# A change to a kernel

A Trainium2 kernel in Tile for eight cores. Each change is traced through the code before it is run; then its result is given, and at the end why.

## The reference

~~~python
import numpy as np
import jax
import jax.numpy as jnp
def _softmax(x, axis=-1):
    return jax.nn.softmax(x, axis=axis)
def _gelu(x):
    return jax.nn.gelu(x, approximate=True)
def _silu(x):
    return jax.nn.silu(x)
def _sigmoid(x):
    return jax.nn.sigmoid(x)
def _layernorm(x, axis=-1, eps=1e-05):
    m = jnp.mean(x, axis=axis, keepdims=True)
    v = jnp.var(x, axis=axis, keepdims=True)
    return (x - m) / jnp.sqrt(v + eps)
def _scatter_add(tgt, idx, src, axis=0):
    return tgt.at[idx].add(src)
def _segment_sum(src, seg, n):
    return jax.ops.segment_sum(src, seg, n)
kernel_name = 'mk_sandwich_d1_jaxref_r4_fad10a'
def setup_float32(seed: int=0):
    np.random.seed(seed)
    _w = jnp.asarray
    def _L0_attn_setup():
        import jax, jax.numpy as jnp
        import numpy as np
        N_EMBD = 256
        N_HEAD = 16
        HEAD_DIM = N_EMBD // N_HEAD
        LATENT_DIM = N_EMBD // 2
        B, T = (4, 512)
        key = jax.random.key(0)
        ks = jax.random.split(key, 5)
        def init(k, fan_in, fan_out):
            bound = 1.0 / np.sqrt(fan_in)
            return jax.random.uniform(k, (fan_in, fan_out), jnp.float32, -bound, bound)
        return {'x': jax.random.normal(ks[0], (B, T, N_EMBD), jnp.float32), 'Wc_down': init(ks[1], N_EMBD, LATENT_DIM), 'Wq_up': init(ks[2], LATENT_DIM, N_EMBD), 'Wkv_up': init(ks[3], LATENT_DIM, 2 * HEAD_DIM), 'Wc_proj': init(ks[4], N_EMBD, N_EMBD)}
    _L0_attn_in = _L0_attn_setup()
    def _L0_ffn_setup():
        import jax, jax.numpy as jnp
        import numpy as np
        E = 8
        D = 256
        F = 1024
        S, B = (512, 2)
        LN_EPS = 1e-05
        def _moe_forward(input_features, centroids, ln_g, ln_b, W1, b1, W2, b2):
            s, b, d = input_features.shape
            x = jnp.swapaxes(input_features, 0, 1).reshape(-1, d)
            logits = x.astype(jnp.float32) @ centroids.astype(jnp.float32).T
            assign = jnp.argmax(logits, axis=-1)
            onehot = jax.nn.one_hot(assign, E, dtype=x.dtype)
            disp = jnp.einsum('te,td->etd', onehot, x)
            mu = disp.mean(-1, keepdims=True)
            var = disp.var(-1, keepdims=True)
            xn = (disp - mu) * jax.lax.rsqrt(var + LN_EPS)
            xn = xn * ln_g[:, None, :] + ln_b[:, None, :]
            h = jax.nn.relu(jnp.einsum('etd,edf->etf', xn, W1) + b1[:, None, :])
            y = jnp.einsum('etf,efd->etd', h, W2) + b2[:, None, :]
            y = disp + y
            out = jnp.einsum('te,etd->td', onehot, y)
            return jnp.swapaxes(out.reshape(b, s, d), 0, 1)
        key = jax.random.key(0)
        ks = jax.random.split(key, 8)
        scale_in = 1.0 / np.sqrt(D)
        scale_ff = 1.0 / np.sqrt(F)
        return {'input_features': jax.random.normal(ks[0], (S, B, D), dtype=jnp.float32), 'centroids': jax.random.normal(ks[1], (E, D), dtype=jnp.float32) * scale_in, 'ln_g': jnp.ones((E, D), dtype=jnp.float32), 'ln_b': jnp.zeros((E, D), dtype=jnp.float32), 'W1': jax.random.normal(ks[2], (E, D, F), dtype=jnp.float32) * scale_in, 'b1': jax.random.normal(ks[3], (E, F), dtype=jnp.float32) * 0.01, 'W2': jax.random.normal(ks[4], (E, F, D), dtype=jnp.float32) * scale_ff, 'b2': jax.random.normal(ks[5], (E, D), dtype=jnp.float32) * 0.01}
    _L0_ffn_in = _L0_ffn_setup()
    _d = {'L0_attn_x': _L0_attn_in['x'], 'L0_attn_Wc_down': _L0_attn_in['Wc_down'], 'L0_attn_Wq_up': _L0_attn_in['Wq_up'], 'L0_attn_Wkv_up': _L0_attn_in['Wkv_up'], 'L0_attn_Wc_proj': _L0_attn_in['Wc_proj'], 'L0_ffn_centroids': _L0_ffn_in['centroids'], 'L0_ffn_ln_g': _L0_ffn_in['ln_g'], 'L0_ffn_ln_b': _L0_ffn_in['ln_b'], 'L0_ffn_W1': _L0_ffn_in['W1'], 'L0_ffn_b1': _L0_ffn_in['b1'], 'L0_ffn_W2': _L0_ffn_in['W2'], 'L0_ffn_b2': _L0_ffn_in['b2']}
    _x0 = _d['L0_attn_x']
    _d['L0_attn_x'] = jax.random.normal(jax.random.fold_in(jax.random.key(0), 1), (4, 1024, 256), dtype=_x0.dtype)
    del _x0
    return _d
def reference_float32(L0_attn_x, L0_attn_Wc_down, L0_attn_Wq_up, L0_attn_Wkv_up, L0_attn_Wc_proj, L0_ffn_centroids, L0_ffn_ln_g, L0_ffn_ln_b, L0_ffn_W1, L0_ffn_b1, L0_ffn_W2, L0_ffn_b2):
    def _L0_attn_ref(x, Wc_down, Wq_up, Wkv_up, Wc_proj):
        import jax, jax.numpy as jnp
        import numpy as np
        N_EMBD = 256
        N_HEAD = 16
        HEAD_DIM = N_EMBD // N_HEAD
        LATENT_DIM = N_EMBD // 2
        B, T = (4, 512)
        Bsz, Tlen, C = x.shape
        latent = x @ Wc_down
        q = (latent @ Wq_up).reshape(Bsz, Tlen, N_HEAD, HEAD_DIM)
        kv = latent @ Wkv_up
        k, v = (kv[..., :HEAD_DIM], kv[..., HEAD_DIM:])
        scale = 1.0 / np.sqrt(HEAD_DIM)
        att = jnp.einsum('bthd,bsd->bhts', q, k) * scale
        causal = jnp.tril(jnp.ones((Tlen, Tlen), dtype=bool))
        att = jnp.where(causal[None, None], att, -jnp.inf)
        att = jax.nn.softmax(att, axis=-1)
        y = jnp.einsum('bhts,bsd->bthd', att, v).reshape(Bsz, Tlen, C)
        return y @ Wc_proj
    def _L0_ffn_ref(input_features, centroids, ln_g, ln_b, W1, b1, W2, b2):
        import jax, jax.numpy as jnp
        import numpy as np
        E = 8
        D = 256
        F = 1024
        S, B = (512, 2)
        LN_EPS = 1e-05
        def _moe_forward(input_features, centroids, ln_g, ln_b, W1, b1, W2, b2):
            s, b, d = input_features.shape
            x = jnp.swapaxes(input_features, 0, 1).reshape(-1, d)
            logits = x.astype(jnp.float32) @ centroids.astype(jnp.float32).T
            assign = jnp.argmax(logits, axis=-1)
            onehot = jax.nn.one_hot(assign, E, dtype=x.dtype)
            disp = jnp.einsum('te,td->etd', onehot, x)
            mu = disp.mean(-1, keepdims=True)
            var = disp.var(-1, keepdims=True)
            xn = (disp - mu) * jax.lax.rsqrt(var + LN_EPS)
            xn = xn * ln_g[:, None, :] + ln_b[:, None, :]
            h = jax.nn.relu(jnp.einsum('etd,edf->etf', xn, W1) + b1[:, None, :])
            y = jnp.einsum('etf,efd->etd', h, W2) + b2[:, None, :]
            y = disp + y
            out = jnp.einsum('te,etd->td', onehot, y)
            return jnp.swapaxes(out.reshape(b, s, d), 0, 1)
        return _moe_forward(input_features, centroids, ln_g, ln_b, W1, b1, W2, b2)
    x = L0_attn_x
    x = x + _layernorm(_L0_attn_ref(_layernorm(x, axis=-1), L0_attn_Wc_down, L0_attn_Wq_up, L0_attn_Wkv_up, L0_attn_Wc_proj), axis=-1)
    x = x + _layernorm(_L0_ffn_ref(_layernorm(x, axis=-1), L0_ffn_centroids, L0_ffn_ln_g, L0_ffn_ln_b, L0_ffn_W1, L0_ffn_b1, L0_ffn_W2, L0_ffn_b2), axis=-1)
    return x
_drawn_inputs = setup_float32
def setup_float32(seed=0):
    import zlib
    import numpy as np
    out = dict(_drawn_inputs(seed))
    spreads = {'L0_ffn_ln_g': (1.0, 0.2), 'L0_ffn_ln_b': (0.0, 0.311)}
    factors = {'L0_ffn_b1': 22.597, 'L0_ffn_b2': 8.0}
    for name, (base, spread) in spreads.items():
        noise = np.random.default_rng([zlib.crc32(name.encode()), seed]).standard_normal(out[name].shape)
        drawn = base * np.exp(spread * noise) if base else spread * noise
        out[name] = jnp.asarray(drawn.astype(out[name].dtype))
    for name, factor in factors.items():
        out[name] = (out[name] * factor).astype(out[name].dtype)
    return out
def setup_inputs():
    return {k: jnp.asarray(v).astype(jnp.bfloat16) for k, v in setup_float32(0).items()}
def reference(**inputs):
    out = reference_float32(**{k: v.astype(jnp.float32) for k, v in inputs.items()})
    return jax.tree.map(lambda v: v.astype(jnp.bfloat16), out)
~~~

## The kernel

This version passes the check below. Parts that the changes do not touch are left out, as marked.

~~~python
import contextlib
import ml_dtypes
import numpy as np
from concourse import mybir
import concourse.bass as bass
from concourse.libnrt import ArmIdentity
from concourse.kernels.custom_comms.operand import get_peer_info
dt = mybir.dt
AF = mybir.ActivationFunctionType
ALU = mybir.AluOpType
ET = mybir.EngineType
AX = mybir.AxisListType
F32, F16, BF = dt.float32, dt.float16, dt.bfloat16
EPS = 1e-5
GROUPS = [[0, 1], [2, 3]]
CAP = 64
NOV = 3
RANGE2 = 256.0
HIGH = 100000
AHEAD = 2
def input_shard_spec():
    return {"L0_attn_x": (("core_a", "core_b"), None, None)}
def _tables():
    p = np.arange(128)
    ident = np.eye(128)
    upper = (p[:, None] < p[None, :]).astype(np.float64)
    ones = np.ones((128, 128))
    iota = np.tile(np.arange(896)[None], (128, 1))
# ... lines 29 to 37 left out
    const_d = np.tile((512 - 64 - 64 * np.arange(8))[None], (128, 1))
    t16 = np.concatenate([ident, upper, ones, iota, blocks, cols, const_d, p[:, None], perm, blocks2], 1).astype(np.float16)
    offs = {}
    o = 0
# ... lines 42 to 44 left out
    tok = np.array([2 * (i % 64) + i // 64 for i in range(128)])
    mask = np.stack([(tok[:, None] <= 2 * np.arange(64)[None] + a) for a in range(2)]).astype(np.float16) * np.float16(65504)
    col = np.arange(-768, 1024)
    tok2 = 128 * (col // 128) + tok[col % 128]
    mask2 = np.stack([np.where(tok2[None] <= 2 * p[:, None] + a, 0.0, -1e30) for a in range(2)]).astype(ml_dtypes.bfloat16)
    return t16, offs, mask, mask2
def kernel(tc, ins, outs):
# ... lines 52 to 58 left out
    with contextlib.ExitStack() as es:
        cst = es.enter_context(tc.tile_pool(name="cst", bufs=1))
        wk = es.enter_context(tc.tile_pool(name="wk", bufs=2))
        pp = es.enter_context(tc.tile_pool(name="pp", bufs=13))
        ps_s = es.enter_context(tc.tile_pool(name="ps_s", bufs=2, space=bass.MemoryType.PSUM))
        ps_v = es.enter_context(tc.tile_pool(name="ps_v", bufs=1, space=bass.MemoryType.PSUM))
        ps_w = es.enter_context(tc.tile_pool(name="ps_w", bufs=2, space=bass.MemoryType.PSUM))
        pro_es = contextlib.ExitStack()
        pro = pro_es.enter_context(tc.tile_pool(name="pro", bufs=1))
        def psum_v(dtype=F32):
            return ps_v.tile([128, 1024 if dtype == F32 else 2048], dtype, name="v", tag="v")
        PVs = [None, None]
        def psum_s():
            return ps_s.tile([128, 2, 512], F32, name="s", tag="s")
        def psum_w(dtype=F32):
            return ps_w.tile([128, 512 if dtype == F32 else 1024], dtype, name="w", tag="w")
        xt = pro.tile([128, 4, 2, 256], BF, name="xt")
        def load_x(j, eng):
            eng.dma_start(out=xt[:, j], in_=x[0, 256 * j:256 * j + 256, :].rearrange("(p s) d -> p s d", s=2))
        T16 = cst.tile([128, t16.shape[1]], F16, name="T16")
        wc = cst.tile([128, 2, 128], BF, name="wc")
        wq = cst.tile([128, 256], BF, name="wq")
        wkv = cst.tile([128, 32], BF, name="wkv")
# ... lines 82 to 92 left out
        mask = cst.tile([128, 64], F16, name="mask")
        xo = cst.tile([128, 4, 256], BF, name="xo")
        mask2 = pro.tile([128, 1792], BF, name="mask2")
        wp = cst.tile([128, 2, 256], BF, name="wp")
        cen = cst.tile([8, 256], BF, name="cen")
        lng = cst.tile([128, 256], BF, name="lng")
        lnb = cst.tile([128, 256], BF, name="lnb")
        b2 = cst.tile([128, 256], BF, name="b2")
        b1 = cst.tile([128, 1024], BF, name="b1")
        W1 = cst.tile([128, 8, 2, 1024], BF, name="W1")
        W2 = cst.tile([128, 8, 8, 256], BF, name="W2")
        mhalf = cst.tile([128, 8], F32, name="mhalf")
        nc.gpsimd.memset(mhalf[:], -0.5)
        eps = cst.tile([128, 2], F32, name="eps")
        nc.gpsimd.memset(eps[:, 0:1], EPS)
        nc.gpsimd.memset(eps[:, 1:2], EPS * EPS)
        wqp = cst.tile([128, 16, 32], BF, name="wqp")
        wkp = cst.tile([128, 4, 32], BF, name="wkp")
        v_sb = cst.tile([128, 8, 32], F16, name="v_sb")
        def zero(t):
            nc.gpsimd.memset(t.bitcast(dt.uint32), 0)
# ... lines 114 to 132 left out
        def tab(n, rows=128):
            o, w = offs[n]
            return T16[0:rows, o:o + w]
        ident, upper, ones = tab("ident"), tab("upper"), tab("ones")
        xn = pro.tile([128, 4, 2, 256], F16, name="xn")
        xnT = pro.tile([128, 2, 4, 256], F16, name="xnT")
        latT = pro.tile([128, 4, 256], F16, name="latT")
        kT = cst.tile([128, 1024], F16, name="kT")
        qT = cst.tile([128, 4, 512], F16, name="qT")
        kTz = cst.tile([128, 4, 1024], F16, name="kTz")
        sqk = pro.tile([32, 1024], BF, name="sqk")
        sqq = pro.tile([128, 4, 512], BF, name="sqq")
        mv1 = cst.tile([128, 4, 2, 2], F32, name="mv1")
        rs1 = cst.tile([128, 4, 2], F32, name="rs1")
        latv = latT[:].rearrange("l j t -> l (j t)").rearrange("l (b c) -> l b c", c=128)
        def rsqrt(dst, src, on_act):
            if on_act:
                nc.scalar.activation(dst, src, AF.Ln)
                nc.scalar.activation(dst, dst, AF.Exp, scale=-0.5)
            else:
                n = src.shape[-1]
                nc.gpsimd.tensor_tensor(out=dst, in0=src, in1=mhalf[:, 0:n], op=ALU.pow)
        def rsqrt_var(dst, var, on_act):
            if on_act:
                nc.scalar.activation(dst, var, AF.Ln, bias=eps[:, 0:1])
                nc.scalar.activation(dst, dst, AF.Exp, scale=-0.5)
            else:
                nc.vector.tensor_scalar(dst, var, EPS, None, op0=ALU.add)
                rsqrt(dst, dst, False)
        def copy(dst, src, on_act):
            if on_act:
                nc.scalar.copy(out=dst, in_=src)
            else:
                nc.vector.tensor_copy(out=dst, in_=src)
        def pro_stats(j, on_act):
            st = wk.tile([128, 2, 6], F32, name="st")
            for s in range(2):
                nc.vector.bn_stats(out=st[:, s], in_=xt[:, j, s])
            for s in range(2):
                nc.vector.bn_aggr(out=mv1[:, j, s], in_=st[:, s])
            nc.vector.tensor_scalar(rs1[:, j], mv1[:, j, :, 1], EPS, None, op0=ALU.add)
            rsqrt(rs1[:, j], rs1[:, j], on_act)
        def pro_norm(j):
            for s in range(2):
                nc.vector.tensor_scalar(xn[:, j, s], xt[:, j, s], mv1[:, j, s, 0:1], rs1[:, j, s:s + 1], op0=ALU.subtract, op1=ALU.mult)
        def pro_xT(j, act):
            pT = psum_w(F16)
            for k in range(2):
                for s in range(2):
                    nc.tensor.transpose(pT[:, (2 * k + s) * 128:(2 * k + s) * 128 + 128], xn[:, j, s, 128 * k:128 * k + 128], ident)
            for k in range(2):
                src = pT[:, 256 * k:256 * k + 256].rearrange("p (s h c) -> p h s c", s=2, h=2)
                dst = xnT[:, k, j].rearrange("p (h s c) -> p h s c", h=2, s=2)
                copy(dst, src, act and k == 0)
        def pro_lat(j, act):
            pl = psum_w()
            for k in range(2):
                nc.tensor.matmul(pl[:, 0:256], wc[:, k], xnT[:, k, j], start=(k == 0), stop=(k == 1))
            copy(latT[:, j], pl[:, 0:256], act)
        def pro_kv(j, act):
            pk = psum_w()
            nc.tensor.matmul(pk[:, 0:256], wkp[:].rearrange("p r c -> p (r c)"), latT[:, j], start=True, stop=True)
            for h in range(2):
                nc.tensor.matmul(pk[:, 256 + 16 * h:272 + 16 * h], latT[:, j, 128 * h:128 * h + 128], wkv[:, 16:32], start=True, stop=True)
            nc.vector.tensor_scalar(kT[:, 256 * j:256 * j + 256], pk[:, 0:256], kbias[:], None, op0=ALU.add)
            copy(v_sb[:, 2 * j:2 * j + 2, 1:17], pk[:, 256:288].rearrange("p (h c) -> p h c", h=2), act)
        def pro_q(jj, hg, act):
            pq = psum_w()
            for i in range(2):
                g = 2 * hg + i
                nc.tensor.matmul(pq[:, 256 * i:256 * i + 256], wqp[:, 4 * g:4 * g + 4].rearrange("p h c -> p (h c)"),
                                 latv[:, 4 * jj:4 * jj + 4, bass.ds(par * 64, 64)], start=True, stop=True)
            copy(qT[:, 2 * hg:2 * hg + 2, 256 * jj:256 * jj + 256], pq[:, 0:512].rearrange("p (g c) -> p g c", g=2), act)
        def padded_keys():
            zero(kTz[:].rearrange("p r t -> p (r t)"))
            for r in range(4):
                nc.gpsimd.tensor_copy(out=kTz[32 * r:32 * r + 32, r], in_=kT[32 * r:32 * r + 32])
        def squares_k():
            nc.vector.tensor_tensor(out=sqk[:], in0=kT[0:32], in1=kT[0:32], op=ALU.mult)
        def squares_q(jj):
            nc.vector.tensor_tensor(out=sqq[:, :, 256 * jj:256 * jj + 256], in0=qT[:, :, 256 * jj:256 * jj + 256], in1=qT[:, :, 256 * jj:256 * jj + 256], op=ALU.mult)
        def chunks(grp):
            q0, w = 128 * grp[0], 128 * len(grp)
            for kb in range(2 * grp[-1] + 2):
                c0 = max(q0, 64 * kb)
                n = q0 + w - c0
                gpc = 2 if n > 128 else 4
                for g0 in range(0, 4, gpc):
                    for rp in range(2):
                        yield kb, c0, n, gpc, g0, rp
        def score_exp(P, ch, padded=False):
            kb, c0, n, gpc, g0, rp = ch
# ... lines 225 to 236 left out
        def newP():
            return pp.tile([128, 2, 512], F16, name="P", tag="P")
        def diag_mask(P, ch):
            kb, c0, n, gpc, g0, rp = ch
            if c0 == 64 * kb:
                pview = P[:, :, 0:gpc * n].rearrange("p r (g c) -> p r g c", g=gpc)
                nc.vector.tensor_tensor(out=pview[:, :, :, 0:64], in0=pview[:, :, :, 0:64],
                                        in1=mask[:].unsqueeze(1).unsqueeze(1).to_broadcast([128, 2, gpc, 64]), op=ALU.min)
        def add_values(pair, grp):
            q0 = 128 * grp[0]
            kb, c0, n, gpc, g0, _ = pair[0][1]
            gi_ = GROUPS.index(grp)
            if PVs[gi_] is None:
                PVs[gi_] = psum_v()[:].rearrange("p (g c) -> p g c", g=4)
            PV = PVs[gi_]
            for gi in range(0, gpc, 2):
                g = g0 + gi
                for rp in range(2):
                    for ri in range(2):
                        r = 2 * rp + ri
                        nc.tensor.matmul(PV[32 * r:32 * r + 32, g:g + 2, c0 - q0:c0 - q0 + n], v_sb[:, kb],
                                         pair[rp][0][:, ri, gi * n:(gi + 2) * n].rearrange("p (g c) -> p g c", g=2),
                                         start=(kb == 0), stop=(kb == 2 * grp[-1] + 1), skip_group_check=True)
        cT = cst.tile([128, 2, 8], BF, name="cT")
        gT = cst.tile([128, 2, 8], F32, name="gT")
        bT = cst.tile([128, 2, 8], F32, name="bT")
        def small_tables():
            pc = psum_w(BF)
            for k in range(2):
                for i, src in enumerate((cen, lng, lnb)):
                    nc.tensor.transpose(pc[:, 16 * i + 8 * k:16 * i + 8 * k + 8], src[0:8, 128 * k:128 * k + 128], identb[:])
            for i, dst in enumerate((cT, gT, bT)):
                nc.vector.tensor_copy(out=dst[:], in_=pc[:, 16 * i:16 * i + 16].rearrange("p (k e) -> p k e", k=2))
        def pairs(grp):
            chs = list(chunks(grp))
            return [(chs[i], chs[i + 1]) for i in range(0, len(chs), 2)]
        for j in range(2):
            pro_stats(j, True)
        pro_norm(0)
        pro_norm(1)
        kbias = cst.tile([128, 1], F32, name="kbias")
        nc.vector.tensor_reduce(out=kbias[:], in_=ident.rearrange("p (r c) -> p r c", r=4)[:, :, 16:17].rearrange("p r c -> p (r c)"), axis=AX.X, op=ALU.add)
        sel32 = cst.tile([128, 1], F32, name="sel32")
        nc.vector.tensor_reduce(out=sel32[:], in_=ident.rearrange("p (r c) -> p r c", r=4)[:, :, 0:16], axis=AX.XY, op=ALU.add)
        sel = cst.tile([128, 1], BF, name="sel")
        nc.vector.tensor_copy(out=sel[:], in_=sel32[:])
        ident32 = cst.tile([128, 128], F32, name="ident32")
        nc.gpsimd.tensor_copy(out=ident32[:], in_=ident)
        identb = cst.tile([8, 8], BF, name="identb")
# ... lines 286 to 305 left out
        A, B = GROUPS
        pairsA, pairsB = pairs(A), pairs(B)
        def scored(pair, padded=False):
            res = []
            for ch in pair:
                P = newP()
                score_exp(P, ch, padded)
                diag_mask(P, ch)
                res.append((P, ch))
            return tuple(res)
        def attend(todo, grp):
            prev = None
            for pair in todo:
                cur = scored(pair)
                if prev:
                    add_values(prev, grp)
                prev = cur
            return prev
# ... lines 324 to 338 left out
        nm = wk.tile([128, 2], F32, name="nm")
# ... lines 340 to 344 left out
        nmr = wk.tile([1, 2], F32, name="nmr")
        nc.vector.tensor_reduce(out=nmr[:], in_=pnt[0:1, 0:256].rearrange("p (a b) -> p a b", a=2), axis=AX.X, op=ALU.max)
        safe = cst.tile([1, 1], dt.int32, name="safe")
        nc.vector.tensor_scalar(safe[:], nmr[:, 0:1], nmr[:, 1:2], RANGE2, op0=ALU.mult, op1=ALU.is_le)
        ok = nc.values_load(safe[0:1, 0:1], engines=[ET.PE, ET.Activation, ET.DVE, ET.Pool, ET.SP], min_val=0, max_val=1)
        with tc.If(ok == 0, preferred_fallthrough_block=False):
            nc.sync.dma_start(out=mask2[:], in_=d_mask2[bass.ds(par, 1)].rearrange("o p c -> (o p) c"))
            with tc.For_i(0, 4) as j:
                mrow = wk.tile([128, 4, 128], F16, name="mrow", bufs=1)
                nc.vector.memset(mrow[:], 0.0)
                mq = wk.tile([128, 4, 128], F16, name="mq", bufs=1)
                nc.vector.tensor_copy(out=mq[:], in_=qT[:, :, bass.ds(j * 128, 128)])
                mm = wk.tile([128, 1024], BF, name="mm", bufs=1)
# ... lines 358 to 377 left out
        late = es.enter_context(tc.tile_pool(name="late", bufs=1))
# ... lines 379 to 382 left out
        WxA = late.tile([128, NOV, 4, 1024], BF, name="Wx")
        c32 = cst.tile([128, 6], F32, name="c32")
        tail = [False]
        flip = [0]
        wn = [0]
        spare = []
        def evac(dst, src, relu=False, dve=False):
            flip[0] ^= 1
            if tail[0] and not dve:
                if relu:
                    nc.scalar.activation(dst, src, AF.Relu)
                else:
                    nc.scalar.copy(out=dst, in_=src)
            elif relu:
                nc.vector.tensor_scalar(dst, src, 0.0, None, op0=ALU.max)
            else:
                nc.vector.tensor_copy(out=dst, in_=src)
        def work():
            wn[0] += 1
            if tail[0] and wn[0] % 3:
                if not spare:
                    sa, sb = psum_s(), psum_s()
                    spare.extend([sa[:, 0], sb[:, 0], sa[:, 1], sb[:, 1]])
                return spare.pop(0)
            return psum_w()
        nsl = 512 + CAP * NOV
        ne = CAP * NOV
        V = [{}, {}]
        def front(gi_, grp):
            nt = len(grp)
            PV = PVs[gi_]
            small = psum_v if tail[0] else psum_w
            G = f"g{gi_}"
            if gi_:
                Wx = [[pp.tile([128, 1024], BF, name="P", tag="P") for _ in range(4)] for _ in range(NOV)]
            else:
                Wx = [[WxA[:, b, i] for i in range(4)] for b in range(NOV)]
            t_sb = cst.tile([128, nt, 256], F32, name="t_" + G)
            xln = cst.tile([128, nt, 256], F16, name="xln_" + G)
            xn4 = cst.tile([128, nt, 256], F16, name="xn4_" + G)
            OH = cst.tile([128, nt, 8], F16, name="OH_" + G)
            cc = cst.tile([128, nt], F32, name="cc_" + G)
            idx = cst.tile([128, nt], F32, name="idx_" + G)
            yu = wk.tile([128, 4, 256], F16, name="yu", bufs=1)
            for hb in range(2):
                if tail[0] and hb == 0:
                    nc.scalar.mul(out=yu[:, 0:2], in_=PV[:, 0:2], mul=1.0 / 256)
                else:
                    nc.vector.tensor_scalar(yu[:, 2 * hb:2 * hb + 2], PV[:, 2 * hb:2 * hb + 2], 1.0 / 256, None, op0=ALU.mult)
            yield
            pu = small(F16)
            for t in range(nt):
                for g in range(4):
                    nc.tensor.transpose(pu[:, 512 * t + 128 * g:512 * t + 128 * g + 128], yu[:, g, 128 * t:128 * t + 128], ident)
            puv = pu[:, 0:512 * nt].rearrange("p (t h c) -> p t h c", t=nt, c=32)
            rden = wk.tile([128, nt, 16], F32, name="rden", bufs=1)
            nc.vector.reciprocal(rden[:], puv[:, :, :, 0])
            y = wk.tile([128, nt, 16, 16], F16, name="y", bufs=1)
            nc.vector.tensor_tensor(out=y[:], in0=puv[:, :, :, 1:17], in1=rden[:].unsqueeze(3).to_broadcast([128, nt, 16, 16]), op=ALU.mult)
            yield
            yield
            py = small(F16)
            for t in range(nt):
                for k in range(2):
                    o = 128 * (2 * t + k)
                    nc.tensor.transpose(py[:, o:o + 128], y[:, t, 8 * k:8 * k + 8].rearrange("p h d -> p (h d)"), ident)
            yT = wk.tile([128, 2 * nt, 128], F16, name="yT", bufs=1)
            evac(yT[:], py[:, 0:256 * nt].rearrange("p (a c) -> p a c", c=128))
            yield
            pr = small()
            st2 = wk.tile([128, nt, 6], F32, name="st2")
            mv2 = wk.tile([128, nt, 2], F32, name="mv2")
            rs2 = wk.tile([128, nt], F32, name="rs2")
# ... lines 456 to 461 left out
            rsqrt_var(rs2[:], mv2[:, :, 1], True)
            yield
            yield
            st3 = wk.tile([128, nt, 6], F32, name="st3")
            mv3 = wk.tile([128, nt, 2], F32, name="mv3")
            rs3 = wk.tile([128, 2, nt], F32, name="rs3")
            for t, j in enumerate(grp):
                nc.vector.scalar_tensor_tensor(t_sb[:, t], pr[:, 256 * t:256 * t + 256], rs2[:, t:t + 1], xo[:, j], op0=ALU.mult, op1=ALU.add)
                nc.vector.bn_stats(out=st3[:, t], in_=t_sb[:, t])
# ... lines 471 to 475 left out
            nc.scalar.activation(rs3f, rs3f, AF.Exp, scale=-0.5)
            yield
            yield
            for t in range(nt):
                nc.vector.tensor_scalar(xln[:, t], t_sb[:, t], mv3[:, t, 0:1], rs3[:, 0, t:t + 1], op0=ALU.subtract, op1=ALU.mult)
            for t in range(nt):
                nc.gpsimd.tensor_scalar(xn4[:, t], t_sb[:, t], mv3[:, t, 0:1], rs3[:, 1, t:t + 1], op0=ALU.subtract, op1=ALU.mult)
            yield
            px = small(F16)
            for t in range(nt):
# ... lines 486 to 488 left out
            xT = wk.tile([128, 4, 128], F16, name="xT", bufs=1)
            evac(xT[:], px[:, 0:512].rearrange("p (a c) -> p a c", a=4))
            yield
            plg = small()
            for t in range(nt):
                for k in range(2):
                    nc.tensor.matmul(plg[:, 8 * t:8 * t + 8], xT[:, 2 * t + k], cT[:, k], start=(k == 0), stop=(k == 1))
            lg = wk.tile([128, nt, 8], F32, name="lg")
            nc.vector.tensor_copy(out=lg[:], in_=plg[:, 0:8 * nt].rearrange("p (t e) -> p t e", e=8))
            ix = wk.tile([128, nt, 8], dt.uint32, name="ix")
            mx = wk.tile([128, nt, 8], F32, name="mx")
# ... lines 500 to 504 left out
            for t in range(nt):
                nc.vector.tensor_scalar(OH[:, t], tab("iota")[:, 0:8], idx[:, t:t + 1], None, op0=ALU.is_equal)
            yield
            yield
            prk = small()
            for t in range(nt):
                for t2 in range(t):
                    nc.tensor.matmul(prk[:, 8 * t:8 * t + 8], ones, OH[:, t2], start=(t2 == 0), stop=False)
                nc.tensor.matmul(prk[:, 8 * t:8 * t + 8], upper, OH[:, t], start=(t == 0), stop=True)
            for t in range(nt):
                nc.tensor.matmul(prk[:, 8 * nt:8 * nt + 8], ones, OH[:, t], start=(t == 0), stop=(t == nt - 1))
            slot = cst.tile([128, nt], F32, name="slot_" + G)
            rk = wk.tile([128, 2, nt], F32, name="rk")
            tmp = wk.tile([128, nt, 8], F32, name="tmp")
            nc.vector.tensor_tensor(out=tmp[:], in0=OH[:], in1=prk[:, 0:8 * nt].rearrange("p (t e) -> p t e", e=8), op=ALU.mult)
            nc.vector.tensor_reduce(out=rk[:, 0], in_=tmp[:], axis=AX.X, op=ALU.add)
            slot1 = cst.tile([128, nt], F32, name="slot1_" + G)
            far = wk.tile([128, nt], F32, name="far")
            nc.vector.scalar_tensor_tensor(slot1[:], idx[:], float(CAP), rk[:, 0], op0=ALU.mult, op1=ALU.add)
            nc.vector.tensor_scalar(far[:], rk[:, 0], float(CAP), 4096.0, op0=ALU.is_ge, op1=ALU.mult)
            nc.vector.tensor_tensor(out=slot1[:], in0=slot1[:], in1=far[:], op=ALU.add)
            Pm = late.tile([128, nt, nsl], F16, name="Pm", bufs=2)
            for t in range(nt):
                nc.vector.tensor_scalar(Pm[:, t, 0:512], tab("iota")[:, 0:512], slot1[:, t:t + 1], None, op0=ALU.is_equal)
            cnt = wk.tile([128, 8], F32, name="cnt")
            nc.vector.tensor_copy(out=cnt[:], in_=prk[:, 8 * nt:8 * nt + 8])
            novf = wk.tile([128, 8], F32, name="novf")
            nc.vector.tensor_scalar(novf[:], cnt[:], float(CAP), None, op0=ALU.is_gt)
            for k in range(2, NOV + 1):
                nc.vector.scalar_tensor_tensor(novf[:], cnt[:], float(CAP * k), novf[:], op0=ALU.is_gt, op1=ALU.add)
            incl = wk.tile([128, 8], F32, name="incl")
            nc.vector.tensor_tensor_scan(incl[:], ones[:, 0:8], novf[:], 0.0, op0=ALU.mult, op1=ALU.add)
            exi = cst.tile([1, 8], dt.int32, name="exi_" + G)
            exc = wk.tile([128, NOV, 8], F32, name="exc")
            exf = cst.tile([128, NOV], F32, name="exf_" + G)
            nc.vector.tensor_tensor(out=exc[:], in0=incl[:].unsqueeze(1).to_broadcast([128, NOV, 8]),
                                    in1=tab("iota")[:, 0:NOV].unsqueeze(2).to_broadcast([128, NOV, 8]), op=ALU.is_le)
            nc.vector.tensor_reduce(out=exf[:], in_=exc[:], axis=AX.X, op=ALU.add)
            nc.vector.tensor_scalar(exf[:], exf[:], 7.0, None, op0=ALU.min)
            nc.vector.tensor_copy(out=exi[:, 0:NOV], in_=exf[0:1])
            nc.vector.tensor_copy(out=exi[:, NOV:NOV + 1], in_=incl[0:1, 7:8])
            for k in range(NOV):
                ex = nc.sync.value_load(exi[0:1, k:k + 1], min_val=0, max_val=7)
                for i in range(2):
                    nc.sync.dma_start(out=Wx[k][i][:, :], in_=ins["L0_ffn_W1"][bass.ds(ex, 1), 128 * i:128 * i + 128].rearrange("o p f -> p (o f)"))
                for i in range(2):
                    nc.sync.dma_start(out=Wx[k][2 + i][:, :].rearrange("p (k d) -> p k d", k=4),
                                      in_=ins["L0_ffn_W2"][bass.ds(ex, 1), 512 * i:512 * i + 512].rearrange("o (k p) d -> p (o k) d", p=128))
            V[gi_].update(locals())
            dd = wk.tile([128, 8], F32, name="dd")
            nc.vector.tensor_tensor(out=dd[:], in0=incl[:], in1=novf[:], op=ALU.subtract)
            nc.vector.scalar_tensor_tensor(dd[:], dd[:], float(CAP), tab("const_d"), op0=ALU.mult, op1=ALU.add)
            tmp2 = wk.tile([128, nt, 8], F32, name="tmp2")
            nc.vector.tensor_tensor(out=tmp2[:], in0=OH[:], in1=dd[:].unsqueeze(1).to_broadcast([128, nt, 8]), op=ALU.mult)
            nc.vector.tensor_reduce(out=rk[:, 1], in_=tmp2[:], axis=AX.X, op=ALU.add)
            nc.vector.scalar_tensor_tensor(slot[:], rk[:, 0], float(CAP), rk[:, 1], op0=ALU.is_ge, op1=ALU.mult)
            nc.vector.tensor_tensor(out=slot[:], in0=slot[:], in1=rk[:, 0], op=ALU.add)
            nc.vector.scalar_tensor_tensor(slot[:], idx[:], float(CAP), slot[:], op0=ALU.mult, op1=ALU.add)
            V[gi_].update(locals())
            yield
        def dispatch(gi_, grp):
            nt = len(grp)
            v = V[gi_]
            slot, exf, xn4, Pm = v["slot"], v["exf"], v["xn4"], v["Pm"]
            xs = late.tile([128, 2, 512], F16, name="xs")
            pv = psum_v() if tail[0] else None
            pds = [pv[:, 512 * k:512 * k + 512] if tail[0] else psum_w() for k in range(2)]
            for k in range(2):
                for t in range(nt):
                    nc.tensor.matmul(pds[k][:, 0:512], xn4[:, t, 128 * k:128 * k + 128], Pm[:, t, 0:512], start=(t == 0), stop=(t == nt - 1))
            for k in range(2):
                nc.vector.tensor_tensor(out=xs[:, k, 0:512].rearrange("p (e c) -> p e c", e=8), in0=pds[k][:, 0:512].rearrange("p (e c) -> p e c", e=8),
                                        in1=gT[:, k].unsqueeze(2).to_broadcast([128, 8, 64]), op=ALU.mult)
                nc.vector.tensor_tensor(out=xs[:, k, 0:512], in0=xs[:, k, 0:512], in1=bx[:, k], op=ALU.add)
                yield
            for t in range(nt):
                nc.vector.tensor_scalar(Pm[:, t, 512:nsl], tab("iota")[:, 512:nsl], slot[:, t:t + 1], None, op0=ALU.is_equal)
            oho = late.tile([128, NOV, CAP], F16, name="oho", bufs=2)
            nc.vector.tensor_tensor(out=oho[:], in0=exf[:].unsqueeze(2).to_broadcast([128, NOV, CAP]),
                                    in1=tab("pcol").unsqueeze(1).to_broadcast([128, NOV, CAP]), op=ALU.is_equal)
            ohf = oho[:].rearrange("p k c -> p (k c)")
            V[gi_].update(locals())
        def begin(gi_):
            V[gi_]["hT"] = late.tile([128, 8, 512], F16, name="hT")
            V[gi_]["ysb"] = late.tile([128, 6, 256], F16, name="ysb", bufs=2)
        nbT = late.tile([128, 4, 8], F32, name="nbT")
        bsel = late.tile([128, 4, 8, 32], BF, name="bsel")
        b2p = late.tile([128, 256], F16, name="b2p")
        def fold_b1():
            zero(bsel[:].rearrange("p f e c -> p (f e c)"))
            pb = psum_w(BF)
            for i in range(4):
                nc.tensor.transpose(pb[:, 8 * i:8 * i + 8], b1[0:8, 256 * i:256 * i + 128], identb[:])
            pbv = pb[:, 0:32].rearrange("p (f e) -> p f e", e=8)
            nc.vector.tensor_scalar(nbT[:], pbv, -1.0, None, op0=ALU.mult)
            for g in range(2):
                nc.vector.tensor_copy(out=bsel[:, :, 4 * g:4 * g + 4, g], in_=pbv[:, :, 4 * g:4 * g + 4])
            p2 = psum_w()
            nc.tensor.matmul(p2[:, 0:256], tab("perm"), b2[:], start=True, stop=False, skip_group_check=True)
            for i in range(4):
                for g in range(2):
                    for c in range(4):
                        nc.tensor.matmul(p2[32 * c:32 * c + 32, 0:256], bsel[:, i, c + 4 * g], W2[:, c + 4 * g, 2 * i],
                                         start=False, stop=(i == 3 and g == 1), skip_group_check=True)
            nc.vector.tensor_copy(out=b2p[:], in_=p2[:, 0:256])
        def fixed(gi_, grp):
            v = V[gi_]
            xs, hT, ysb = v["xs"], v["hT"], v["ysb"]
            for f in range(8):
                ph = work()
                if f % 2:
                    nc.tensor.matmul(ph[:, 0:512], b1[:, 128 * f:128 * f + 128], tab("blocks"), start=True, stop=False, skip_group_check=True)
                for e in range(8):
                    for k in range(2):
                        nc.tensor.matmul(ph[:, 64 * e:64 * e + 64], W1[:, e, k, 128 * f:128 * f + 128], xs[:, k, 64 * e:64 * e + 64],
                                         start=(f % 2 == 0 and e == 0 and k == 0), stop=(k == 1), skip_group_check=True)
                if f % 2:
                    nc.scalar.activation(hT[:, f, 0:512], ph[:, 0:512], AF.Relu)
                else:
                    nc.vector.tensor_tensor(out=hT[:, f, 0:512].rearrange("p (e c) -> p e c", e=8), in0=ph[:, 0:512].rearrange("p (e c) -> p e c", e=8),
                                            in1=nbT[:, f // 2].unsqueeze(2).to_broadcast([128, 8, 64]), op=ALU.max)
                yield
            for ep in range(4):
                py2 = work()
                for i in range(2):
                    o = 64 * (2 * ep + i)
                    nc.tensor.matmul(py2[64 * i:64 * i + 64, 0:256], tab("blocks2")[:, o:o + 64], b2p[:], start=True, stop=False, skip_group_check=True)
                for f in range(8):
                    for i in range(2):
                        e = 2 * ep + i
                        nc.tensor.matmul(py2[64 * i:64 * i + 64, 0:256], hT[:, f, 64 * e:64 * e + 64], W2[:, e, f], start=False, stop=(f == 7), skip_group_check=True)
                evac(ysb[:, ep], py2[:, 0:256])
                yield ep
        def extra(gi_, grp, b0, nb, dve=False):
            v = V[gi_]
            nt = len(grp)
            ysb, xn4, Pm, Wx = (v[k] for k in ("ysb", "xn4", "Pm", "Wx"))
            ohb = v["ohf"][:, 64 * b0:64 * (b0 + nb)]
            n = 64 * nb
            xsx = wk.tile([128, 2, 128], F16, name="xsx", bufs=1)
            hTx = wk.tile([128, 8, 128], F16, name="hTx", bufs=1)
            s0 = 512 + 64 * b0
            pg = work()
            for i, src in enumerate((lng, lnb)):
                for k in range(2):
                    nc.tensor.matmul(pg[:, n * (2 * i + k):n * (2 * i + k + 1)], src[:, 128 * k:128 * k + 128], ohb, start=True, stop=True)
            gx = wk.tile([128, 2, 2, 128], F32, name="gx", bufs=1)
            evac(gx[:, :, :, 0:n], pg[:, 0:4 * n].rearrange("p (i k c) -> p i k c", i=2, k=2), dve=dve)
            pd = work()
            for k in range(2):
                for t in range(nt):
                    nc.tensor.matmul(pd[:, n * k:n * k + n], xn4[:, t, 128 * k:128 * k + 128], Pm[:, t, s0:s0 + n], start=(t == 0), stop=(t == nt - 1))
            xe = wk.tile([128, 2, 128], F32, name="xe", bufs=1)
            nc.vector.tensor_tensor(out=xe[:, :, 0:n], in0=pd[:, 0:2 * n].rearrange("p (k c) -> p k c", k=2), in1=gx[:, 0, :, 0:n], op=ALU.mult)
            nc.vector.tensor_tensor(out=xsx[:, :, 0:n], in0=xe[:, :, 0:n], in1=gx[:, 1, :, 0:n], op=ALU.add)
            yield
            nf = 8 // nb
            for f0 in range(0, 8, nf):
                ph = work()
                for f in range(f0, f0 + nf):
                    o = n * (f - f0)
                    nc.tensor.matmul(ph[:, o:o + n], b1[:, 128 * f:128 * f + 128], ohb, start=(f == f0), stop=False, skip_group_check=True)
                    for b in range(nb):
                        for k in range(2):
                            nc.tensor.matmul(ph[:, o + 64 * b:o + 64 * b + 64], Wx[b0 + b][k][:, 128 * f:128 * f + 128], xsx[:, k, 64 * b:64 * b + 64],
                                             start=False, stop=(k == 1), skip_group_check=True)
                evac(hTx[:, f0:f0 + nf, 0:n], ph[:, 0:512].rearrange("p (f c) -> p f c", f=nf), relu=True, dve=dve)
            yield
            py2 = work()
            for i in range(nb):
                nc.tensor.matmul(py2[64 * i:64 * i + 64, 0:256], ohb[:, 64 * i:64 * i + 64], b2[:], start=True, stop=False, skip_group_check=True)
            for f in range(8):
                for i in range(nb):
                    o = 64 * (f % 2 if nb == 1 else i)
                    nc.tensor.matmul(py2[o:o + 64, 0:256], hTx[:, f, 64 * i:64 * i + 64], Wx[b0 + i][2 + f // 4][:, 256 * (f % 4):256 * (f % 4) + 256],
                                     start=(nb == 1 and f == 1), stop=(f >= 6), skip_group_check=True)
            evac(ysb[:, 4 + min(b0, 1)], py2[:, 0:256], dve=dve)
            yield
        def unsort(gi_, grp):
            nt = len(grp)
            v = V[gi_]
            slot = v["slot"]
            psl = work()
            for t in range(nt):
                dg = wk.tile([128, 128], F16, name="dg")
                nc.gpsimd.tensor_scalar(dg[:], ident, slot[:, t:t + 1], None, op0=ALU.mult)
                nc.tensor.matmul(psl[:, 128 * t:128 * t + 128], ones, dg[:], start=True, stop=True)
            srow = late.tile([128, 128 * nt], F16, name="srow", bufs=2)
            evac(srow[:], psl[:, 0:128 * nt])
            PT = late.tile([128, 6, 128 * nt], F16, name="PT", bufs=2)
            for s in range(6):
                nc.gpsimd.tensor_scalar(PT[:, s], srow[:], c32[:, s:s + 1], None, op0=ALU.is_equal)
            yield
            V[gi_].update(locals())
        def back(gi_, grp, parts):
            v = V[gi_]
            PT, ysb, xln = v["PT"], v["ysb"], v["xln"]
            if -1 in parts:
                v["pm"] = psum_v()
            for t in range(len(grp)):
                dst = v["pm"][:, 512 * t:512 * t + 256]
                for s in parts:
                    if s < 0:
                        nc.tensor.matmul(dst, ident, xln[:, t], start=True, stop=False, skip_group_check=True)
                    else:
                                nc.tensor.matmul(dst, PT[:, s, 128 * t:128 * t + 128], ysb[:, s], start=False, stop=(s in (3, 5)), skip_group_check=True)
        def finish(gi_, grp):
            nt = len(grp)
            G = f"g{gi_}"
            v = V[gi_]
            cc, t_sb, pm = v["cc"], v["t_sb"], v["pm"]
            og = cst.tile([128, nt, 256], BF, name="og_" + G)
            mv4 = wk.tile([128, nt, 2], F32, name="mv4")
            rs4 = wk.tile([128, nt], F32, name="rs4")
            st4 = wk.tile([128, nt, 6], F32, name="st4")
            nm4 = wk.tile([128, 1], F32, name="nm4")
            for t in range(nt):
                nc.gpsimd.tensor_scalar(t_sb[:, t], t_sb[:, t], cc[:, t:t + 1], None, op0=ALU.subtract)
            for t in range(nt):
                nc.vector.bn_stats(out=st4[:, t], in_=pm[:, 512 * t:512 * t + 256])
# ... lines 725 to 727 left out
            w4 = wk.tile([128, nt, 256], F32, name="w4", bufs=1)
            nc.vector.tensor_scalar(w4[:, 0], pm[:, 0:256], mv4[:, 0, 0:1], rs4[:, 0:1], op0=ALU.subtract, op1=ALU.mult)
            nc.scalar.activation(w4[:, 1], pm[:, 512:768], AF.Identity, scale=rs4[:, 1:2], bias=nm4[:])
            for t in range(nt):
                nc.vector.tensor_tensor(out=og[:, t], in0=w4[:, t], in1=t_sb[:, t], op=ALU.add)
            yield
            every = evs[gi_]
            with tc.collective(replica_groups=[list(range(8))], shared_outs=[every], sems=1, alternate_barrier_sems=True) as col:
# ... lines 736 to 738 left out
                    root = by_logical[arm.logical - r]
                    if r != 0:
                        pi = get_peer_info(arm.pa, root.pa)
                        col.remote_dma(every[:, r].rearrange("p t d -> p (t d)"), og[:].rearrange("p t d -> p (t d)"), remote_sem=recv, pid=pi.peer_pid, routing_id=pi.peer_routing_id, dma_engine_mask=pi.peer_dma_mask)
                    else:
                        col.wait_entry_barrier(synchronizes=[every])
                        tot = sum(bin(get_peer_info(by_logical[arm.logical + k].pa, root.pa).peer_dma_mask).count("1") for k in range(1, 8))
                        col.wait_inc(recv, tot, acquire=[every])
            ov = out.rearrange("b (j p s) d -> p b s j d", j=4, s=2)
            oeng = nc.scalar if gi_ else nc.sync
            for t, j in enumerate(grp):
                oeng.dma_start(out=ov[:, 0, 0, j], in_=og[:, t])
            for r in range(1, 8):
                (oeng if r % 2 else nc.sync).dma_start(out=ov[:, r // 2, r % 2, grp[0]:grp[-1] + 1], in_=every[:, r])
        every_ = kTz[:].rearrange("p r t -> p (r t)").bitcast(BF).rearrange("p (r t d) -> p r t d", r=8, d=256)
        evs = [every_, every_]
        nc.vector.tensor_copy(out=c32[:], in_=tab("cols"))
        bx = late.tile([128, 2, 512], F16, name="bx")
        nc.gpsimd.tensor_copy(out=bx[:].rearrange("p k (e c) -> p k e c", e=8), in_=bT[:].unsqueeze(3).to_broadcast([128, 2, 8, 64]))
        fA = front(0, A)
        with tc.high_priority(offset=HIGH):
            next(fA)
        with tc.high_priority(offset=HIGH):
            for pair in pairsB[AHEAD:]:
                with tc.manual_schedule(engines={ET.PE}):
                    ahead.append(scored(pair, True))
                    add_values(ahead.pop(0), B)
                for _ in range(1):
                    next(fA, None)
            with tc.manual_schedule(engines={ET.PE}):
                while ahead:
                    add_values(ahead.pop(0), B)
        def run(*gens):
            for g in gens:
                for _ in g:
                    pass
        with tc.high_priority(offset=HIGH):
            run(fA)
        with tc.high_priority(offset=HIGH // 2):
            run(dispatch(0, A))
        fold_b1()
        tail[0] = True
        def nov(gi_):
            return nc.values_load(V[gi_]["exi"][0:1, NOV:NOV + 1], engines=[ET.PE, ET.DVE], min_val=0, max_val=NOV)
        novA = nov(0)
        begin(0)
        run(unsort(0, A))
        fix, ex = fixed(0, A), extra(0, A, 0, 1)
        for i, _ in enumerate(fix):
            if i in (5, 7, 9):
                next(ex, None)
        run(ex)
        with tc.high_priority(offset=HIGH):
            run(front(1, B))
        begin(1)
        with tc.high_priority(offset=HIGH // 2):
            run(dispatch(1, B))
        back(0, A, (-1, 4, 0, 1, 2, 3))
        run(unsort(1, B))
        fix, ex = fixed(1, B), extra(1, B, 0, 1)
        for _ in range(8):
            next(fix)
        novB = nov(1)
        spare.clear()
        with tc.If(novA > 1, preferred_fallthrough_block=False):
            run(extra(0, A, 1, 2, dve=True))
            back(0, A, (5,))
        spare.clear()
        with tc.high_priority(offset=HIGH // 4):
            run(finish(0, A))
        with tc.manual_schedule(engines={ET.PE}):
            next(ex)
            next(fix)
            next(ex)
            next(fix)
            run(ex)
            next(fix)
            back(1, B, (-1, 0, 4, 1))
            run(fix)
            back(1, B, (2, 3))
        spare.clear()
        with tc.If(novB > 1, preferred_fallthrough_block=False):
            run(extra(1, B, 1, 2, dve=True))
            back(1, B, (5,))
        spare.clear()
        run(finish(1, B))
~~~

## The check

Each version is built for the chip and then run in the instruction-level simulator with its race detector on. The run must end, and the outputs must be finite and agree with the reference within bounds. A version can fail by a data race, a semaphore race, a deadlock, NaN or inf, wrong values, a read of memory that it has not written, or a refusal by the build. The simulator fills memory that was never written with NaN and refuses most reads of bytes that still belong to an earlier tile. Tile gives a tile its slot at its first write; tiles of one tag take their slots in the order in which the code first writes them, while other ready work may be reordered; a deadlock over slots is found when the kernel is built. The race detector takes semaphore waits and drains, with what follows from them, as order. Queue order serves between TensorE's matmuls and transposes, except in the row-tile case below; on another engine it does not order a compute instruction's write after an earlier compute instruction's read, whatever the distance. It also counts as data races, when nothing orders them, two engines on one PSUM bank and 32-partition quadrant, reads included; two matmuls from different row tiles of one tiling mode into one bank and quadrant; and two Pool instructions in which different Q7 cores both read or both write the same 16 partitions, the cores being counted from each operand's start partition. A wait on an engine's compute instruction covers its earlier compute instructions. Most reads of SBUF or PSUM bytes last written under another tensor's name are refused, padding included.

## Change 1, to the kernel above

~~~diff
--- before.py
+++ after.py
@@ -425,8 +425,8 @@
             idx = cst.tile([128, nt], F32, name="idx_" + G)
             yu = wk.tile([128, 4, 256], F16, name="yu", bufs=1)
             for hb in range(2):
-                if tail[0] and hb == 0:
-                    nc.scalar.mul(out=yu[:, 0:2], in_=PV[:, 0:2], mul=1.0 / 256)
+                if tail[0]:
+                    nc.scalar.mul(out=yu[:, 2 * hb:2 * hb + 2], in_=PV[:, 2 * hb:2 * hb + 2], mul=1.0 / 256)
                 else:
                     nc.vector.tensor_scalar(yu[:, 2 * hb:2 * hb + 2], PV[:, 2 * hb:2 * hb + 2], 1.0 / 256, None, op0=ALU.mult)
             yield
@@ -528,6 +528,8 @@
                 nc.vector.tensor_scalar(Pm[:, t, 0:512], tab("iota")[:, 0:512], slot1[:, t:t + 1], None, op0=ALU.is_equal)
             cnt = wk.tile([128, 8], F32, name="cnt")
             nc.vector.tensor_copy(out=cnt[:], in_=prk[:, 8 * nt:8 * nt + 8])
+            V[gi_].update(locals())
+            yield
             novf = wk.tile([128, 8], F32, name="novf")
             nc.vector.tensor_scalar(novf[:], cnt[:], float(CAP), None, op0=ALU.is_gt)
             for k in range(2, NOV + 1):
@@ -562,10 +564,10 @@
             nc.vector.scalar_tensor_tensor(slot[:], idx[:], float(CAP), slot[:], op0=ALU.mult, op1=ALU.add)
             V[gi_].update(locals())
             yield
-        def dispatch(gi_, grp):
+        def sort_in(gi_, grp):
             nt = len(grp)
             v = V[gi_]
-            slot, exf, xn4, Pm = v["slot"], v["exf"], v["xn4"], v["Pm"]
+            xn4, Pm = v["xn4"], v["Pm"]
             xs = late.tile([128, 2, 512], F16, name="xs")
             pv = psum_v() if tail[0] else None
             pds = [pv[:, 512 * k:512 * k + 512] if tail[0] else psum_w() for k in range(2)]
@@ -577,13 +579,19 @@
                                         in1=gT[:, k].unsqueeze(2).to_broadcast([128, 8, 64]), op=ALU.mult)
                 nc.vector.tensor_tensor(out=xs[:, k, 0:512], in0=xs[:, k, 0:512], in1=bx[:, k], op=ALU.add)
                 yield
+            v["xs"] = xs
+        def dispatch(gi_, grp):
+            nt = len(grp)
+            v = V[gi_]
+            slot, exf, Pm = v["slot"], v["exf"], v["Pm"]
             for t in range(nt):
                 nc.vector.tensor_scalar(Pm[:, t, 512:nsl], tab("iota")[:, 512:nsl], slot[:, t:t + 1], None, op0=ALU.is_equal)
             oho = late.tile([128, NOV, CAP], F16, name="oho", bufs=2)
             nc.vector.tensor_tensor(out=oho[:], in0=exf[:].unsqueeze(2).to_broadcast([128, NOV, CAP]),
                                     in1=tab("pcol").unsqueeze(1).to_broadcast([128, NOV, CAP]), op=ALU.is_equal)
             ohf = oho[:].rearrange("p k c -> p (k c)")
-            V[gi_].update(locals())
+            v["ohf"] = ohf
+            yield
         def begin(gi_):
             V[gi_]["hT"] = late.tile([128, 8, 512], F16, name="hT")
             V[gi_]["ysb"] = late.tile([128, 6, 256], F16, name="ysb", bufs=2)
@@ -758,13 +766,16 @@
         fA = front(0, A)
         with tc.high_priority(offset=HIGH):
             next(fA)
+        FRONT = 12
+        npre = 0
         with tc.high_priority(offset=HIGH):
             for pair in pairsB[AHEAD:]:
                 with tc.manual_schedule(engines={ET.PE}):
                     ahead.append(scored(pair, True))
                     add_values(ahead.pop(0), B)
-                for _ in range(1):
-                    next(fA, None)
+                if npre < FRONT:
+                    next(fA)
+                    npre += 1
             with tc.manual_schedule(engines={ET.PE}):
                 while ahead:
                     add_values(ahead.pop(0), B)
@@ -773,9 +784,11 @@
                 for _ in g:
                     pass
         with tc.high_priority(offset=HIGH):
-            run(fA)
+            for _ in range(FRONT - npre):
+                next(fA)
         with tc.high_priority(offset=HIGH // 2):
-            run(dispatch(0, A))
+            run(sort_in(0, A))
+            run(fA, dispatch(0, A))
         fold_b1()
         tail[0] = True
         def nov(gi_):
@@ -788,11 +801,14 @@
             if i in (5, 7, 9):
                 next(ex, None)
         run(ex)
+        begin(1)
         with tc.high_priority(offset=HIGH):
-            run(front(1, B))
-        begin(1)
+            fB = front(1, B)
+            for _ in range(FRONT + 1):
+                next(fB)
+            run(sort_in(1, B))
         with tc.high_priority(offset=HIGH // 2):
-            run(dispatch(1, B))
+            run(fB, dispatch(1, B))
         back(0, A, (-1, 4, 0, 1, 2, 3))
         run(unsort(1, B))
         fix, ex = fixed(1, B), extra(1, B, 0, 1)
~~~

### Trace

1. The diff, hunk by hunk.
 - `front`, `yu`: in the tail both halves of `PV` (tag `v`, two banks) are scaled by ScalarE. Previously VectorE did the second half.
 - `front`, after `cnt`: a `V[gi_].update(locals())` and a `yield` are added.
 - `dispatch` is split. `sort_in` makes `xs` and the PSUM `pds`. `dispatch` keeps `Pm[:, t, 512:nsl]` and `oho`, and stores `ohf`.
 - Driver for A: `FRONT = 12`, counter `npre`, then `sort_in(0, A)`, then `run(fA, dispatch(0, A))` at `HIGH // 2`.
 - Driver for B: `begin(1)` moves ahead of the front; 13 calls of `next(fB)`, then `sort_in(1, B)`, then the rest.

2. First hunk. Is `nc.scalar.mul(out=yu[:, 2 * hb:2 * hb + 2], in_=PV[:, 2 * hb:2 * hb + 2], mul=1.0 / 256)` legal, and complete? `PV` is `[128, 4, 256]` F32, 4 KiB per partition, so hb=0 reads bank 0 of the pair and hb=1 reads bank 1. The output is F16 in SBUF. The Trainium skill's PSUM page lets ScalarE read any dtype there. The halves 0:2 and 2:4 together cover `yu[:, 0:4]`, which the transposes of `yu[:, g]` read for g = 0..3. The factor 2^-8 is the same on both engines. With `tail[0]` false (group A), the `else` line still handles both halves.

3. The next writer of that PSUM is `pu = small(F16)`, for B a `psum_v` of the single-slot tag `v`. Could a transpose overwrite `PV` while ScalarE still reads it? `pu` gets its slot only after the accessors of the `PV` tile are finished, and both ScalarE instructions are such accessors. The transposes also read `yu`, which both `mul` calls write. That is ordered.

4. Count of the yields in `front`, as printed: after `yu` 1; after `y` 2, 3; after `yT` 4; after `rsqrt_var` 5, 6; after the `Exp` of `rs3f` 7, 8; after `xn4` 9; after `xT` 10; after `OH` 11, 12; the new one 13; the last 14. Omitted stretches inside `front` could hold others, but the printed total agrees with the driver's 1 + 12.

5. Does A stop exactly at 13? One `next(fA)` comes before the loop. For `pairsB` with grp [2, 3], kb runs 0..7 with q0 = 256 and w = 256. For kb 0..4, n = 256; for kb 5, c0 = 320 and n = 192. These six have `gpc = 2`, four chunks, two pairs each: 12 pairs. For kb 6, n = 128, and for kb 7, n = 64, with `gpc = 4`, one pair each: 2 more. That makes 14, and `pairsB[AHEAD:]` has 12. First trip: npre 0→1, yield 2. Middle trip, the sixth: npre 6, yield 7. Last: npre 12, yield 13. Then `range(FRONT - npre)` is `range(0)`. B makes `FRONT + 1` = 13 calls, the same place.

6. What does `sort_in` find at yield 13? It reads `xn4, Pm = v["xn4"], v["Pm"]`. The new `V[gi_].update(locals())` stands just ahead of the yield, so both names exist. `xn4` is written for every t before yield 9. `Pm[:, t, 0:512]` is written for t = 0, 1 just above `cnt`, from `slot1`. The matmuls read only `Pm[:, t, 0:512]`, so the unwritten columns 512:704 are not touched yet.

7. Would anything after yield 13 need PSUM that `sort_in` takes over? For B, `prk` is `psum_v`, and `pv = psum_v()` in `sort_in` takes the same one slot. The readers of `prk` are the `tmp` product and `nc.vector.tensor_copy(out=cnt[:], in_=prk[:, 8 * nt:8 * nt + 8])`, both ahead of the yield. The rest uses `cnt`, `novf`, `incl`, `rk[:, 0]`, `OH` and `idx`, all in SBUF. So `pv` waits only for accesses earlier in the code, with no cycle. For A, `tail[0]` is still False, so `pds` are two `psum_w` tiles in a two-slot tag after `prk`; `fold_b1` takes later ones.

8. Python state. `run(fA, dispatch(0, A))` creates the `dispatch` generator, but its body starts only at its first iteration, after `fA` is exhausted. By then the final `V[gi_].update(locals())` has stored `exf`, and `slot` is fully written. `dispatch` reads `slot, exf, Pm`, writes `Pm[:, t, 512:nsl]` and `oho`, and sets `v["ohf"]` before its `yield`. Both t are covered, 192 columns each. `extra` reads `Pm[:, t, s0:s0 + n]` with s0 = 512 + 64*b0, up to 704 for b0 = 1, nb = 2: inside.

9. Is a key lost, since `dispatch` no longer stores all its locals? `fixed` uses `xs, hT, ysb`; `extra` uses `ysb, xn4, Pm, Wx, ohf`; `unsort` `slot`; `back` `PT, ysb, xln`; printed `finish` `cc, t_sb, pm`. `v["xs"] = xs` runs after the last yield of `sort_in`, and `run` drives it to exhaustion. The second update from `front` has no local called `xs`, `hT` or `ysb`, so it overwrites none of them, and the moved `begin(1)` keeps its tiles. Lines of `finish` are left out; nothing printed there needs a dropped name.

10. Slots. `begin(1)` only calls `tile()`; `hT` (one slot) and `ysb` are first written in `fixed(1, B)`, which still follows `fixed(0, A)`. `xs` has one slot: B's first write comes after the reads of `fixed(0, A)` in the code. `ysb` of A lives in one of two slots until `back`. B's twelve `Wx` tiles of tag `P` are first written by the DMAs, now after `sort_in`, but every score tile `P` has its last reader in the earlier `add_values`; 12 fit in 13. Tag `v` order is `prk`, `pv`, then `pm` of `back(0, ...)`, as the code writes it, and `pm` needs nothing that waits behind it except PE work already ahead.

11. `rk` is one tile over the split: `rk[:, 0]` before, `rk[:, 1]` after, and `rk[:, 0]` read later in `slot`. Could its slot be reused in between? `sort_in` allocates no `rk`, and the other group's is separate by two slots and by all its accessors. `novf`, `incl`, `exc`, `dd` and `tmp2` begin and end after the yield.

12. Does the lower priority of the overflow part expose `exi` or `Wx`? `novA` loads `exi[0:1, NOV:NOV + 1]` after `run(fA, ...)`, and columns 0..NOV are written by two copies before it. `extra` reads `Wx` after the DMAs in the code, so it depends on them. Priority changes ready order only; the dependences remain. `Pm[:, t, 512:nsl]` may be written near the PE reads of 0:512, disjoint bytes of SBUF.

13. Weighing. The values are arithmetically the same, each moved read has an earlier writer under its own name, and no PSUM reader was left behind the split. The riskiest new access is `pv` in `sort_in(1, B)` taking the single slot of `prk` while `front` is suspended; the `cnt` copy ahead of the new yield closes it. A slot cycle found by the build remains a small risk. The forecast is a pass.

Verdict before the run: it passes the check (chance of passing: 92 in 100).

### Result

The version passed the check.

## Why change 1 passed

A near version gave wrong values:

~~~text
AssertionError: relative error 4.839098e-01 > 2e-2
assert 0.48390976507554 < 0.02
~~~

From that version to this one:

~~~diff
--- before.py
+++ after.py
@@ -427,5 +427,5 @@
             for hb in range(2):
                 if tail[0]:
-                    nc.scalar.mul(out=yu[:, 0:2], in_=PV[:, 0:2], mul=1.0 / 256)
+                    nc.scalar.mul(out=yu[:, 2 * hb:2 * hb + 2], in_=PV[:, 2 * hb:2 * hb + 2], mul=1.0 / 256)
                 else:
                     nc.vector.tensor_scalar(yu[:, 2 * hb:2 * hb + 2], PV[:, 2 * hb:2 * hb + 2], 1.0 / 256, None, op0=ALU.mult)
@@ -527,8 +527,8 @@
             for t in range(nt):
                 nc.vector.tensor_scalar(Pm[:, t, 0:512], tab("iota")[:, 0:512], slot1[:, t:t + 1], None, op0=ALU.is_equal)
-            V[gi_].update(locals())
-            yield
             cnt = wk.tile([128, 8], F32, name="cnt")
             nc.vector.tensor_copy(out=cnt[:], in_=prk[:, 8 * nt:8 * nt + 8])
+            V[gi_].update(locals())
+            yield
             novf = wk.tile([128, 8], F32, name="novf")
             nc.vector.tensor_scalar(novf[:], cnt[:], float(CAP), None, op0=ALU.is_gt)
@@ -767,5 +767,5 @@
         with tc.high_priority(offset=HIGH):
             next(fA)
-        FRONT = 13
+        FRONT = 12
         npre = 0
         with tc.high_priority(offset=HIGH):
~~~

The easiest place to break is the ScalarE evacuation of `PV` for group B. `yu` is filled by a loop of two trips, and the transposes then read `yu[:, g, ...]` for g = 0..3. So the two destination slices must cover 0:2 and 2:4. The line `nc.scalar.mul(out=yu[:, 2 * hb:2 * hb + 2], in_=PV[:, 2 * hb:2 * hb + 2], mul=1.0 / 256)` does that.

The near version wrote `yu[:, 0:2]` from `PV[:, 0:2]` on both trips, so B's `yu[:, 2:4]` was never written. The tag has `bufs=1`, so those bytes most likely held group A's scaled values. That fits a finite error of 4.839098e-01 rather than NaN. The message names no buffer, so what those bytes held is likely, not shown; that the half went unwritten is plain from the diff. The deciding rule is that every element read whose value reaches the output must first be written in its own tile.

The other differing lines look harmless to values. With `FRONT = 13` and the yield ahead of `cnt`, A gets 1 + 12 + 1 calls and B gets 14, both reaching the last yield before `sort_in`. The split at yield 13 holds because `cnt` is copied out of `prk` before `pv` takes the one `v` slot.

On a chip. No chip run of this version is shown, and a pass in the simulator leaves that open.

The trace in hindsight. The forecast was right. Step 2 decided it: it checked that halves 0:2 and 2:4 together cover the four `yu` groups the transposes read, which is what the near version lacked. Step 7 closed the reuse of `prk`'s slot by `pv`; the near run reuses that slot too, but only after `front` has reached its last yield, so it does not exercise the split. Recounted: 14 pairs for B, 12 after `AHEAD`, 13 yields on each side. The pass settles the slot cycle that step 13 left open. Step 4 rested partly on left-out lines of `front` holding no other yield, and step 9 on those of `finish`.

To carry over. When a branch that served one trip of a loop is widened to serve all trips, check that its source and destination slices move with the loop index and together cover everything the next reader takes.
